# A change to a kernel

A Trainium2 kernel in raw Bass. Each change is traced through the code before it is run; then its result is given, and at the end why.

## The inputs

From the reference program:

~~~python
kernel_name = 'mk_xattn_ffn_d1_seqx_r4_185b08'
~~~

The reference program's inputs, by name, type and shape:

~~~text
x: float32 [8, 512, 256]
ctx_1024: float32 [8, 512, 256]
fside_1xSxS2_0: float32 [1, 512, 512]
mask_BxS2_bk0: bool [8, 512]
L0_xattn_in_proj_w: float32 [768, 256]
L0_xattn_in_proj_b: float32 [768]
L0_xattn_out_proj_w: float32 [256, 256]
L0_xattn_out_proj_b: float32 [256]
L0_ffn_w_gate: float32 [704, 256]
L0_ffn_w_up: float32 [704, 256]
L0_ffn_w_down: float32 [256, 704]
~~~

## The kernel

This version passes the check below. Parts that the changes do not touch are left out, as marked.

~~~python
from contextlib import ExitStack
import concourse.bass as bass
from concourse import mybir
P = 128
F32 = mybir.dt.float32
F32R = mybir.dt.float32r
U32 = mybir.dt.uint32
U8 = mybir.dt.uint8
ALU = mybir.AluOpType
ACT = mybir.ActivationFunctionType
AX = mybir.AxisListType
H, D = 16, 16
# ... lines 13 to 20 left out
def xattn_ffn(nc, x, ctx, bias, mask, w_in, b_in, w_out, b_out, w_gate, w_up, w_down, out):
    B, S, E = x.shape
    I = w_gate.shape[0]
    NT = S // P
    EC = E // P
    SC = S // P
    ROWS = B * NT
# ... lines 28 to 32 left out
    N_OCT = 2 * B
# ... lines 34 to 44 left out
    with cx:
# ... lines 46 to 119 left out
        w_gu_high = stack[:, (2 * N_OCT - 3) % SLOTS, :, :, :].rearrange("p x k s -> p (x k s)")[:, 0:EC * GU].rearrange("p (c n) -> p c n", c=EC)
# ... lines 121 to 166 left out
        psum = cx.enter_context(nc.psum_tensor("psum", [P, 8, 512], F32))
        ps_score, ps_O = psum[:, 0:3, :], psum[:, 6, :]
        ps_T = (psum[:, 3, :], psum[:, 7, :])
        M0, M1 = psum[:, 4, :], psum[:, 5, :]
# ... lines 171 to 233 left out
        def wait(eng, s, value):
            if isinstance(value, int) and value <= 0:
                return
            eng.wait_ge(s, value)
        def batches(eng, body):
            for b in range(B):
# ... lines 240 to 244 left out
        def is_last(b):
            return b == B - 1
        def has_next2(b):
            return b + 2 < B
# ... lines 249 to 251 left out
        def exists(n):
            return 0 <= n < N_OCT
# ... lines 254 to 264 left out
        WEIGHTS_AT = {8: (0, M0), 10: (1, M0), 12: (2, M0), 16: (3, M1), 21: (4, M0), 23: (5, M0), 25: (6, M0), 28: (7, M1),
                      31: (8, M0)}
# ... lines 267 to 272 left out
        def ffn_head(step, *iterations):
            for n in iterations:
                step(n, n % 2)
        def ffn_loop(eng, step, start=-2):
            first, (lo, hi), last = row_tiles(0)
            for n in first:
                if n >= start:
                    step(n, n % 2)
            UNROLL = 6
            assert lo % UNROLL == 0 and (hi - lo) % UNROLL == 0
            with eng.Fori(lo // UNROLL, hi // UNROLL) as group:
                for i in range(UNROLL):
                    step(group * UNROLL + i, i % 2)
            for n in last:
                step(n, n % 2)
        def is_row(n, m):
            return isinstance(n, int) and n == m
        def hT_bank(m):
            return ps_gu if is_row(m, ROWS - 2) else ps_h
        EARLY = 3
        def y_bank(m, par):
            if is_row(m, ROWS - 3):
                return psum[:, 2, 0:E]
            return psum[:, 3, 0:E] if is_row(m, ROWS - 2) else ps_y[:, par, :]
        def live(m):
            return not isinstance(m, int) or 0 <= m < ROWS
# ... lines 299 to 320 left out
        def _(sp):
# ... lines 322 to 389 left out
            def body(b):
# ... lines 391 to 398 left out
                if not last:
# ... lines 400 to 413 left out
                    if not has_next2(b):
                        sp.wait_ge(q_ready, N_OCT)
# ... lines 416 to 420 left out
            def step(n, par):
                m = n - 4
                if live(m):
# ... lines 424 to 426 left out
            ffn_loop(sp, step)
# ... lines 428 to 430 left out
        def _(pool):
# ... lines 432 to 467 left out
            def weights_scale(z):
                pool.wait_ge(gw_max, z + 1)
                wait(pool, gw_q, z - 3)
                pool.tensor_scalar(w_s[:, z % 4, :], w_am[:, z % 4, :], -1.0 / 6.0, -MIN_SCALE, ALU.mult, ALU.min)
                pool.tensor_scalar(w_r[:, z % 4, :], w_am[:, z % 4, :], TIE_DOWN / 6.0, MIN_SCALE, ALU.mult, ALU.max).then_inc(gw_scaled, 1)
            def weights_piece(z):
                y = w_piece.rearrange("p (n k) -> p n k", k=BLOCK)
                pool.wait_ge(gw_y, z + 1)
                pool.tensor_tensor(y, y, w_s[:, z % 4, :].unsqueeze(2).to_broadcast([P, WPC // BLOCK, BLOCK]), ALU.mult).then_inc(gw_q, 1)
            pool.memset(stack[:, 0, :, 0:2, :].bitcast(F32), 0.0).then_inc(stack_zero, 1)
            rstd_of(0)
            pool.memset(vv, 0.0).then_inc(const_step, 1)
            pool.wait_ge(const_step, 4)
            for o in range(EC):
                pool.memset(vv[:, o, :, 0:8 * VW].rearrange("p c (h m) -> p c h m", m=VW)[:, :, :, D:VW], 1.0).then_inc(vv_zero, 1)
            pool.memset(w_dnT[:, IC - 1, :], 0.0).then_inc(vv_zero, 1)
            pool.memset(w_piece, 0.0).then_inc(vv_zero, 1)
            for tt in range(NT):
                bias_of(0, tt)
                if tt == 1:
                    rstd_of(1)
            pool.wait_ge(small_in, 48)
            def body(b):
                first, last = is_first(b), is_last(b)
                for S_ in range(2 * STEPS):
                    n, o, s = place(b, S_)
                    for r in range(2):
                        if not by_act(n, s, r):
                            less_max(n, s, r)
                    if S_ in (1, 3) and not first:
                        bias_of(b, 2 + S_ // 2)
                    if S_ in (6, 7, 10, 11) and first:
                        add_bo(0 if S_ < 8 else 1, S_ % 4 - 2)
                    if S_ == 9:
                        move_v(b)
                    if S_ == (19 if first else 10) and has_next2(b):
                        rstd_of(b + 2)
                    if S_ in ((24, 26) if first else (19, 21)) and has_next2(b):
                        add_bo(b + 2, S_ // 26 if first else S_ // 20)
                    if S_ == 26 and not first:
                        rstd2_of(b - 1)
                    if S_ in (29, 31) and not last:
                        bias_of(b + 1, (S_ - 29) // 2)
                    for z in pieces_at(b, S_, 1):
                        weights_scale(z)
                    for z in pieces_at(b, S_, 5):
                        weights_piece(z)
            batches(pool, body)
            def step(n, par):
                m = n - 2
                if not live(m) or is_row(m, ROWS - 1):
                    return
                pool.wait_ge(fhd_ready, m + 1)
                if isinstance(m, int) and m == 0:
                    pool.wait_ge(fgu_ready, 1)
                    pool.memset(f_hq[:, :, I:IC * P], 0.0)
# ... lines 524 to 532 stand in the diff
                act.wait_ge(mask_in, 16 * (b + 1))
                wait(act, bias_ready, 4 * b)
                act.activation(mask_neg, mask_u8[:, :], ACT.Copy, scale=MASKED).then_inc(maskneg_ready, 1)
            def take_tx(bp, i, src):
                act.wait_ge(tx_ready, 2 * bp + i + 1)
                act.activation(xnT[:, i, :], src, ACT.Copy).then_inc(tx_taken, 1)
            def take_tc(bp, i, src):
                act.wait_ge(tc_ready, 2 * bp + i + 1)
                act.activation(ctxT_high[:, i, :], src, ACT.Copy).then_inc(tc_taken, 1)
            def take_q(m, o, src):
                act.wait_ge(q_ready, m + 1)
                if m == 1:
                    act.activation(second[:, 0, :], src, ACT.Identity, bias=b_q4[:, o:o + 1]).then_inc(q_second, 1)
                    return
                wait(act, q_plane, 48 * m)
                act.activation(qh, src, ACT.Identity, bias=b_q4[:, o:o + 1]).then_inc(q_high, 1)
            def take_k(m, o, src):
                act.wait_ge(k_ready, m + 1)
                if m == 1:
                    act.activation(second[:, 1, :], src, ACT.Identity, bias=b_qk[:, EC + o:EC + o + 1]).then_inc(k_second, 1)
                    return
                wait(act, k_plane, 48 * m)
                act.activation(kh, src, ACT.Identity, bias=b_qk[:, EC + o:EC + o + 1]).then_inc(k_high, 1)
            def take_O(n, h):
                act.wait_ge(pv_ready, 4 * n + 2 * h + 2)
                wait(act, ot_ready, 2 * n + h)
                act.activation(O_sb, ps_O, ACT.Copy).then_inc(O_taken, 1)
            def take_oT(m, o, src):
                act.wait_ge(oT_ready, m + 1)
                wait(act, o_ready, m - o)
                act.activation(oT[:, o, :], src, ACT.Copy).then_inc(oT_taken, 1)
            def weights_abs(z):
                act.wait_ge(gw_mul, z + 1)
                wait(act, gw_y, z)
                act.activation(w_abs, w_piece, ACT.Abs, scale=PULL).then_inc(gw_abs, 1)
            def weights_store(z):
                act.wait_ge(gw_q, z + 1)
                act.dma_start(rounded[z], w_piece).then_inc(g_stored, 16)
            def weights_load(z):
                g, m = piece_rows(z)
                dst = w_piece.rearrange("p (c n) -> p c n", c=2)
                wait(act, g_stored, 16 * z)
                if g < 2:
                    w = (w_gate, w_up)[g]
                    full = 1 if two_loads(z) else 2
                    act.dma_start(dst[:, 0:full, :], w[m * P:(m + full) * P, :].rearrange("(c p) e -> p c e", p=P)).then_inc(g_in, 16)
                    if full < 2:
                        act.dma_start(dst[0:ILAST, 1, :], w[(IC - 1) * P:I, :]).then_inc(g_in, 16)
                else:
                    cols = min(2 * P, I - m * P)
                    act.dma_start(dst[:, :, 0:cols], w_down.rearrange("(c p) n -> p c n", p=P)[:, :, m * P:m * P + cols]).then_inc(g_in, 16)
            def take_weights(z, bank):
                act.wait_ge(gwT_ready, z + 1)
                src = bank.rearrange("p (c n) -> p c n", c=2)
                g, m = piece_rows(z)
                if g < 2:
                    act.wait_ge(score_ready, TILES * (N_OCT - 1))
# ... lines 590 to 596 left out
            def exp_tile(n, s, r):
# ... lines 598 to 600 left out
                src = DRAIN_T[2 * (s - STEPS + T_LAG) + r] if n == N_OCT - 1 and s >= STEPS - T_LAG else ps_T[r]
# ... lines 602 to 642 left out
            take_q(1, 1, M0)
# ... lines 644 to 651 left out
            def step(b, S_):
                first, last = is_first(b), is_last(b)
                drain = b == B
                if S_ % 8 == 0:
                    n, o, s = place(b, S_ - 16)
                    if exists(n):
                        take_O(n, s // 8)
                n, o, s = place(b, S_ - T_LAG)
                late = exists(n)
                if late:
                    exp_tile(n, s, 0)
                if not drain:
                    if S_ == (2 if first else 0):
                        take_k(2 * b + 1, 1, M1)
                    if S_ in (6, 7) and not last:
                        take_tx(b + 1, S_ - 6, M0)
                    if S_ == 10 and not last:
                        take_tc(b + 1, 0, M1)
                    if S_ == 12 and not last:
                        take_q(2 * b + 2, 0, M0)
                    if S_ == 12 and not last:
                        take_tc(b + 1, 1, M1)
                    if S_ == 15 and not first:
                        take_oT(2 * b - 1, 1, M0)
                    if S_ == 16 and not last:
                        take_k(2 * b + 2, 0, M1)
                    if S_ == 18 and not last:
                        maskneg(b + 1)
                    if S_ == 28 and not last:
                        take_q(2 * b + 3, 1, M0)
                    if S_ == 30:
                        take_oT(2 * b, 0, M0)
                if last and S_ - 1 in WEIGHTS_AT:
                    take_weights(*WEIGHTS_AT[S_ - 1])
                for z in pieces_at(b, S_, 3):
                    weights_abs(z)
                for z in pieces_at(b, S_, STORE):
                    weights_store(z)
                for z in pieces_at(b, S_, LOAD):
                    if z + 1 < PIECES:
                        weights_load(z + 1)
                if first and S_ == 24:
                    act.wait_ge(vv_zero, EC + 2)
                    weights_load(0)
                if drain and S_ == 0:
                    take_weights(*WEIGHTS_AT[31])
                m, o, s1 = place(b, S_ - 1)
                if exists(m) and by_act(m, s1, 1):
                    less_max(m, s1, 1)
                if first and S_ in (1, 2, 3, 4):
                    normalise_x(1, S_ - 1)
                if late:
                    exp_tile(n, s, 1)
            def body(b):
                for S_ in range(2 * STEPS):
                    step(b, S_)
            def x_norm(m, par):
                if not live(m):
                    return
                if isinstance(m, int) and m == EARLY:
                    act.wait_ge(rstd2_ready, 2)
                    act.wait_ge(mv2_copied, 2)
                    act.wait_ge(biased, 2 * B * TILES)
                if isinstance(m, int) and m == 2 * NT - 1:
                    act.wait_ge(rstd2_ready, B)
                    act.wait_ge(mv2_copied, B)
                wait(act, fxn_ready, m)
                act.activation(f_xc, x1[:, one(m), :].rearrange("p o e -> p (o e)"), ACT.Identity,
                               bias=neg_mean2[:, one(m)]).then_inc(fxc_ready, 1)
                act.wait_ge(fxc_ready, m + 1 - EARLY)
                wait(act, fxy_ready, m - 1)
                act.activation(f_xn[:, par, :], f_xc, ACT.Copy, scale=rstd2[:, one(m)]).then_inc(fxn_ready, 1)
            def x_high(m, par):
                act.wait_ge(fxT_ready, m + 1)
                wait(act, fgu_ready, m - 1)
                act.activation(f_xqT_high[:, par, :, :], ps_x[:, 0:E].rearrange("p (c t) -> p c t", c=EC),
                               ACT.Copy).then_inc(fxT_taken, 1)
            def x_abs(m, par):
                act.wait_ge(fxy_ready, m + 1)
                wait(act, fxd_ready, m)
                act.activation(f_xa, f_xy[:, par, :], ACT.Abs, scale=PULL).then_inc(fxa_ready, 1)
            def take_hT(m, par):
                act.wait_ge(fhT_ready, m + 1)
                wait(act, fdn_ready, m - 1)
                bank = hT_bank(m)
                if is_row(m, ROWS - 1):
                    half = IC // 2 * P
                    act.activation(f_hqT[:, par, 0:IC // 2, :], bank[:, 0:half].rearrange("p (c t) -> p c t", t=P), ACT.Copy).then_inc(fhT_half, 1)
                    act.activation(f_hqT[:, par, IC // 2:IC, :], bank[:, half:IC * P].rearrange("p (c t) -> p c t", t=P), ACT.Copy).then_inc(fhT_taken, 1)
                else:
                    act.activation(f_hqT[:, par, :, :], bank[:, 0:IC * P].rearrange("p (c t) -> p c t", t=P), ACT.Copy).then_inc(fhT_taken, 1)
            def h_abs(m, par):
                act.wait_ge(fhy_ready, m + 1)
                wait(act, fhd_ready, m)
                act.activation(f_ha, f_hy[:, par, :], ACT.Abs, scale=PULL).then_inc(fha_ready, 1)
            def ffn_step(n, par):
                if live(n - 3) and not is_row(n - 3, ROWS - 2):
                    take_hT(n - 3, 1 - par)
                if is_row(n, ROWS):
                    take_hT(ROWS - 2, ROWS % 2)
                x_norm(n + 3, 1 - par)
                m = n
                if live(m):
                    act.wait_ge(fgate_ready, m + 1)
                    wait(act, fh_ready, m - 1)
                    act.activation(f_sil[:, par, :], ps_gu[:, 0:I], ACT.Silu).then_inc(fsil_ready, 1)
                if live(n + 2):
# ... lines 759 to 765 stand in the diff
            x_abs(0, 0)
            for S_ in range(1, T_LAG):
                step(B, S_)
            x_high(0, 0)
# ... lines 770 to 777 stand in the diff
            def layernorm_stats(bp, tiles):
                for tt in tiles:
                    dve.bn_stats(stats[:, tt, :], x1[:, one(bp * NT + tt), :].rearrange("p o e -> p (o e)")).then_inc(stats_step, 1)
                if NT - 1 not in tiles:
                    return
                wait(dve, rstd_ready, bp)
                for tt in range(NT):
                    dve.wait_ge(stats_step, bp * NT + tt + 1)
                    dve.bn_aggr(mean_var[:, tt, :], stats[:, tt, :]).then_inc(meanvar_ready, 1)
            def layernorm_apply(bp, tiles):
                dve.wait_ge(rstd_ready, bp + 1)
                dve.wait_ge(meanvar_ready, 4 * bp + 4)
                wait(dve, tx_ready, 2 * bp)
                for tt in tiles:
                    dve.tensor_scalar(xn[:, tt, :], x1[:, one(bp * NT + tt), :].rearrange("p o e -> p (o e)"), mean_var[:, tt, 0:1],
                                      rstd[:, tt:tt + 1], ALU.subtract, ALU.mult).then_inc(xn_ready, 1)
            def low_q(m, o, bank):
                if m == 1:
                    dve.wait_ge(q_second, 1)
                    wait(dve, q_plane, 48)
                    dve.tensor_copy(qh, second[:, 0, :]).then_inc(q_high, 1)
                    dve.wait_ge(q_high, 2)
                    dve.tensor_tensor(ql, second[:, 0, :], qh.bitcast(F32), ALU.subtract).then_inc(q_low, 1)
                    return
                dve.wait_ge(q_high, m + 1)
                wait(dve, q_plane, 48 * m)
                dve.scalar_tensor_tensor(ql, bank, b_q4[:, o:o + 1], qh.bitcast(F32), ALU.add, ALU.subtract).then_inc(q_low, 1)
            def low_k(m, o, bank):
                if m == 1:
                    dve.wait_ge(k_second, 1)
                    wait(dve, k_plane, 48)
                    dve.tensor_copy(kh, second[:, 1, :]).then_inc(k_high, 1)
                    dve.wait_ge(k_high, 2)
                    dve.tensor_tensor(kl, second[:, 1, :], kh.bitcast(F32), ALU.subtract).then_inc(k_low, 1)
                    return
                dve.wait_ge(k_high, m + 1)
                wait(dve, k_plane, 48 * m)
                dve.scalar_tensor_tensor(kl, bank, b_qk[:, EC + o:EC + o + 1], kh.bitcast(F32), ALU.add, ALU.subtract).then_inc(k_low, 1)
            def low_tc(bp, i, bank):
                dve.wait_ge(tc_taken, 2 * bp + i + 1)
                dve.tensor_tensor(ctxT_low[:, i, :], bank, ctxT_high[:, i, :].bitcast(F32), ALU.subtract).then_inc(tc_low, 1)
            def take_v(b, i, bank):
                dve.wait_ge(v_ready, 2 * b + i + 1)
                wait(dve, pv_ready, 8 * b - 4)
                wait(dve, v_moved, b)
                src = bank.rearrange("p (c o h d) -> p c o h d", c=2, o=EC, d=D)
                dst = vv[:, 0, 2 * i:2 * i + 2, 0:8 * VW].rearrange("p c (h m) -> p c h m", m=VW)[:, :, :, 0:D]
                bv = bv_bc[:, 0:P].rearrange("p (h d) -> p h d", d=D)
                dve.tensor_tensor(dst, src[:, :, 0], bv.unsqueeze(1).to_broadcast([P, 2, 8, D]), ALU.add)
                dve.tensor_copy(v_hold[:, 2 * i:2 * i + 2, :, :], src[:, :, 1]).then_inc(v_taken, 1)
            def normalise(m, o, h, src):
                quad = 2 * m + h
                dve.wait_ge(ot_ready, quad + 1)
                v = src.rearrange("p (t j m) -> p t j m", t=NT, j=4)
                dve.reciprocal(inv_sum[:, :, :], v[:, :, :, D]).then_inc(inv_ready, 1)
                dve.wait_ge(inv_ready, quad + 1)
                col = o * P + h * 4 * D
                dve.tensor_tensor(O_n[:, :, col:col + 4 * D].rearrange("p t (j d) -> p t j d", d=D), v[:, :, :, 0:D],
                                  inv_sum[:, :, :].unsqueeze(3).to_broadcast([P, NT, 4, D]), ALU.mult).then_inc(ot_taken, 1)
            def take_out(b, i, src):
                dve.wait_ge(o_ready, 2 * b + i + 1)
                dve.wait_ge(xbo_ready, 2 * (b + 1))
                rows = x1[:, bass.ds(b * NT + 2 * i, 2), :].rearrange("p t e -> p (t e)")
                dve.tensor_tensor(rows, src, rows, ALU.add).then_inc(o_taken, 1)
# ... lines 842 to 939 left out
            def body(b):
                first, last = is_first(b), is_last(b)
                for S_ in range(2 * STEPS):
                    less_scores(b, S_, 0)
                    if S_ == 5 and first:
                        first_quad_in(dve)
                        low_q(1, 1, M0)
                    if S_ == (6 if first else 1):
                        low_k(2 * b + 1, 1, M1)
                    if S_ == 3 and not first:
                        normalise(2 * b - 1, 1, 0, M1)
                    if S_ in (4, 8):
                        take_v(b, S_ // 4 - 1, (M0, M1)[S_ // 4 - 1])
                    if S_ == (11 if last else 14) and not first:
                        normalise(2 * b - 1, 1, 1, M1 if last else M0)
                    if S_ == 17 and not last:
                        low_k(2 * b + 2, 0, M1)
                    if S_ in (19, 27):
                        normalise(2 * b, 0, S_ // 27, M1)
                    if S_ in (20, 24) and not first:
                        take_out(b - 1, S_ // 24, (M0, M1)[S_ // 24])
                    less_scores(b, S_, 1)
                    if S_ in (12, 28) and not last:
                        low_q(2 * b + 2 + S_ // 28, S_ // 28, M0)
                    if S_ in (10, 12) and not last:
                        low_tc(b + 1, S_ // 12, M1)
                    if has_next2(b):
                        stats_at, apply_at = ((15, 16, 17, 18), (21, 22)) if first else ((5, 6, 7, 9), (14, 15))
                        if b < 2 and S_ == stats_at[0]:
                            dve.wait_ge((x2_in, xrest_in)[b], 16)
                        if S_ in stats_at:
                            layernorm_stats(b + 2, [stats_at.index(S_)])
                        if S_ in apply_at:
                            i = 2 * apply_at.index(S_)
                            layernorm_apply(b + 2, (i, i + 1))
                    if S_ in (21, 25) and not first:
                        out_stats(b - 1, S_ // 25)
                    if last:
                        if S_ - 1 in WEIGHTS_AT:
                            weights_low(*WEIGHTS_AT[S_ - 1])
                    for z in pieces_at(b, S_, 0):
                        weights_max(z)
                    for z in pieces_at(b, S_, 2):
                        weights_over(z)
                    for z in pieces_at(b, S_, 4):
                        weights_round(z)
            batches(dve, body)
            def x_low(m, par):
                dve.wait_ge(fxT_taken, m + 1)
                dve.tensor_tensor(f_xqT_low[:, par, :, :].rearrange("p c t -> p (c t)"), ps_x[:, 0:E],
                                  f_xqT_high[:, par, :, :].rearrange("p c t -> p (c t)").bitcast(F32), ALU.subtract).then_inc(fxlow_ready, 1)
            def round_h_up(m, par):
                dve.wait_ge(fha_ready, m + 1)
                wait(dve, fhq_ready, m)
                dve.scalar_tensor_tensor(f_hu, f_ha, MAGIC, f_hy[:, par, :], ALU.max, ALU.add).then_inc(fhu_ready, 1)
            def round_h_down(m):
                dve.wait_ge(fhu_ready, m + 1)
                dve.scalar_tensor_tensor(f_hu, f_ha, MAGIC, f_hu, ALU.max, ALU.subtract).then_inc(fhd_ready, 1)
            def step(n, par):
                mx, mt, mh, m2, mo = n + 2, n + 1, n - 1, n - 2, n - 4
                lo = 0 if live(mh) else NHB
                hi = NHB + NXB if live(mx) else NHB
                def add_out():
                    dve.wait_ge(fdn_ready, mo + 1)
                    if not (isinstance(mo, int) and mo < 2):
                        dve.wait_ge(stored[par], 8 * (mo - par))
                    dve.tensor_tensor(f_out[:, par, :], y_bank(mo, par), x1[:, one(mo), :].rearrange("p o e -> p (o e)"),
                                      ALU.add).then_inc(fout_ready, 1)
                def over_scale():
                    dve.wait_ge(fr_ready, n + 3)
                    wait(dve, fha_ready, mh - 1)
                    dve.tensor_tensor(blocks(f_hy[:, 1 - par, :]), blocks(f_h), spread(f_r[:, 0:NHB], NHB), ALU.mult).then_inc(fhy_ready, 1)
                tail = isinstance(n, int) and n >= ROWS
                if tail and live(m2):
                    round_h_up(m2, par)
                    round_h_down(m2)
                if is_row(m2, ROWS - 1):
                    dve.wait_ge(fhd_ready, ROWS)
                    wait(dve, fhT_ready, m2 - 1)
                    dve.tensor_tensor(blocks(f_hq[:, par, 0:I]), blocks(f_hu), spread(f_s[:, 1 - par, 0:NHB], NHB), ALU.mult).then_inc(fhq_ready, 1)
                if live(mh):
                    dve.wait_ge(fgu_ready, mh + 1)
                    dve.wait_ge(fsil_ready, mh + 1)
# ... lines 1023 to 1030 stand in the diff
                                      apply_absolute_value=True).then_inc(fxm_ready, 1)
                if live(mh):
                    dve.wait_ge(fh_ready, mh + 1)
                    dve.tensor_reduce(ps_am[:, 0:NHB], blocks(f_h), op=ALU.max, axis=AX.X, apply_absolute_value=True).then_inc(fhm_ready, 1)
                if live(n) and not early:
                    x_low(n, par)
                if live(mt):
                    dve.wait_ge(fxa_ready, mt + 1)
                    dve.scalar_tensor_tensor(f_xt, f_xa, MAGIC, f_xy[:, 1 - par, :], ALU.max, ALU.add).then_inc(fxu_ready, 1)
                if lo < hi:
                    if live(mx):
                        dve.wait_ge(fxm_ready, mx + 1)
                        wait(dve, fxq_ready, mx - 2)
                    if live(mh):
                        dve.wait_ge(fhm_ready, mh + 1)
                        wait(dve, fhq_ready, mh - 1)
                    dve.tensor_scalar(f_s[:, par, lo:hi], ps_am[:, lo:hi], -1.0 / 6.0, -MIN_SCALE, ALU.mult, ALU.min)
                    dve.tensor_scalar(f_r[:, lo:hi], ps_am[:, lo:hi], TIE_DOWN / 6.0, MIN_SCALE, ALU.mult, ALU.max).then_inc(fsr_ready, 1)
                if live(mt):
                    dve.wait_ge(fxu_ready, mt + 1)
                    dve.scalar_tensor_tensor(f_xt, f_xa, MAGIC, f_xt, ALU.max, ALU.subtract).then_inc(fxd_ready, 1)
                if lo < hi:
                    dve.wait_ge(fsr_ready, n + 3)
                    dve.reciprocal(f_r[:, lo:hi], f_r[:, lo:hi]).then_inc(fr_ready, 1)
                if live(mt):
                    dve.wait_ge(fxd_ready, mt + 1)
                    wait(dve, fxT_ready, mt - 1)
                    dve.tensor_tensor(blocks(f_xq[:, 1 - par, :]), blocks(f_xt), spread(f_s[:, 1 - par, NHB:NHB + NXB], NXB),
                                      ALU.mult).then_inc(fxq_ready, 1)
                if tail and live(mh):
# ... lines 1061 to 1067 stand in the diff
                    wait(dve, fxu_ready, mx)
# ... lines 1069 to 1075 stand in the diff
            def x_norm(m, par):
                wait(dve, fxy_ready, m - 1)
                dve.tensor_scalar(f_xn[:, par, :], x1[:, m, :], neg_mean2[:, m:m + 1], rstd2[:, m:m + 1],
                                  ALU.add, ALU.mult).then_inc(fxn_ready, 1)
            dve.wait_ge(biased, 2 * B * TILES)
            dve.wait_ge(rstd2_ready, 1)
            dve.wait_ge(mv2_copied, 1)
            x_norm(0, 0)
            x_norm(1, 1)
            dve.wait_ge(exp_ready, TILES * N_OCT - 2 * T_LAG)
            ffn_head(step, -2)
            x_norm(2, 0)
            weights_low(*WEIGHTS_AT[31])
            ffn_head(step, -1)
# ... lines 1090 to 1106 stand in the diff
                return pe.transpose(out_, in_, ident[:, :])
            def make_tx(bp, i, bank):
                pe.wait_ge(xn_ready, 4 * (bp + 1))
                for tt in range(NT):
                    last = transposes(bank[:, tt * P:(tt + 1) * P], xn[:, tt, i * P:(i + 1) * P])
                last.then_inc(tx_ready, 1)
            def make_tc(bp, i, bank):
                pe.wait_ge(ctx_in, 16 * (bp + 1))
                for tt in range(NT):
                    last = transposes(bank[:, tt * P:(tt + 1) * P], ctx_n[:, tt, i * P:(i + 1) * P])
                last.then_inc(tc_ready, 1)
            def make_qk(which, o, piece, bank, ready):
                if which == 0:
                    h, c = piece // 2, piece % 2
                    cols = slice(h * 2 * P, (h + 1) * 2 * P)
                    last = pe.matmul(bank[:, cols], w_qT[:, c, o * P:(o + 1) * P], xnT[:, c, cols], start=c == 0, stop=c == EC - 1)
                else:
                    for j in ((0, 1), (2,), (3, 4), (5,))[piece]:
                        c = j // 3
                        w, y = ((w_kv_high, ctxT_high), (w_kv_high, ctxT_low), (w_kv_low, ctxT_high))[j % 3]
                        last = pe.matmul(bank, w[:, c, o * P:(o + 1) * P], y[:, c, :], start=j == 0, stop=j == 5)
                if piece == 3:
                    last.then_inc(ready, 1)
            def make_v(i, piece, bank):
                x, c = piece // 2, piece % 2
                s = 2 * i + x
                for j in range(3):
                    y, w = ((ctxT_high, w_kv_high), (ctxT_high, w_kv_low), (ctxT_low, w_kv_high))[j]
                    last = pe.matmul(bank[:, x * E:(x + 1) * E], y[:, c, s * P:(s + 1) * P], w[:, c, E:2 * E],
                                     start=c == 0 and j == 0, stop=c == EC - 1 and j == 2)
                if piece == 3:
                    last.then_inc(v_ready, 1)
            def make_ot(quad, bank):
                pe.wait_ge(O_taken, quad + 1)
                for tt in range(NT):
                    last = transposes(bank[:, tt * P:(tt + 1) * P], O_sb[:, tt * P:(tt + 1) * P])
                last.then_inc(ot_ready, 1)
            def make_oT(m, o, bank):
                pe.wait_ge(ot_taken, 2 * m + 2)
                for tt in range(NT):
                    last = transposes(bank[:, tt * P:(tt + 1) * P], O_n[:, tt, o * P:(o + 1) * P])
                last.then_inc(oT_ready, 1)
            def make_out(i, piece, bank):
                x, c = piece // 2, piece % 2
                tt = 2 * i + x
                last = pe.matmul(bank[:, x * E:(x + 1) * E], oT[:, c, tt * P:(tt + 1) * P], w_outT[:, c, :],
                                 start=c == 0, stop=c == EC - 1)
                if piece == 3:
                    last.then_inc(o_ready, 1)
            def make_weights(z, bank):
                pe.wait_ge(gT_in[z % 6], 16 * (z // 6 + 1))
                nat = w_slot[:, z % 6, :].rearrange("p (c n) -> p c n", c=2)
                g, m = piece_rows(z)
                for c in range(2):
                    for i in range(2):
                        rows = min(P, I - (m + i) * P)
# ... lines 1163 to 1185 left out
            def transpose_tile(b, S_, r):
# ... lines 1187 to 1191 left out
                if b == B:
                    i = 2 * S_ + r
                    bank = DRAIN_T[i]
                    if i < 3:
                        pe.wait_ge(biased, 2 * TILES * B - (3, 1, 0)[i])
# ... lines 1197 to 1227 left out
            def heavy(b, S_, pos):
                first, last = is_first(b), is_last(b)
                w, piece = S_ // 4, S_ % 4
                if w == 3:
# ... lines 1232 to 1236 left out
                    make_qk(1, 0, piece, M1, k_ready)
# ... lines 1238 to 1240 left out
                if w == 0:
# ... lines 1242 to 1248 left out
                    make_v(0, piece, M0)
                elif w == 1:
# ... lines 1251 to 1255 left out
                    make_v(1, piece, M1)
                elif w == 2 and not last:
                    if piece == 0:
                        pe.wait_ge(tx_taken, 2 * b + 4)
                    make_qk(0, 0, piece, M0, q_ready)
                elif w == 4 and not first:
                    if piece == 0:
                        pe.wait_ge(oT_taken, 2 * b)
                    make_out(0, piece, M0)
                elif w == 5 and not first:
                    if piece == 0:
                        pe.wait_ge(ot_taken, 4 * b + 1)
                    make_out(1, piece, M1)
                elif w == 6 and not last:
# ... lines 1270 to 1274 left out
                    make_qk(0, 1, piece, M0, q_ready)
                elif w == 7 and not last:
                    if piece == 0:
                        pe.wait_ge(ot_taken, 4 * b + 2)
                    make_qk(1, 1, piece, M1, k_ready)
            def light(b, S_):
                first, last = is_first(b), is_last(b)
                if S_ == 1 and first:
                    for piece in range(4):
                        make_qk(1, 1, piece, M1, k_ready)
# ... lines 1285 to 1287 left out
                if S_ == 2 and not first:
                    pe.wait_ge(k_low, 2 * b + 2)
                    make_ot(4 * b - 2, M1)
                if S_ in (5, 6) and not last:
# ... lines 1292 to 1295 left out
                    make_tx(b + 1, S_ - 5, M0)
                if S_ == 9 and not last:
                    pe.wait_ge(v_taken, 2 * b + 2)
                    make_tc(b + 1, 0, M1)
                if S_ == 11 and not last:
                    pe.wait_ge(tc_low, 2 * b + 3)
                    make_tc(b + 1, 1, M1)
                if S_ == (10 if last else 13) and not first:
# ... lines 1304 to 1307 left out
                    make_ot(4 * b - 1, M1 if last else M0)
                if S_ == 14 and not first:
                    if last:
                        weights_free(2)
                    make_oT(2 * b - 1, 1, M0)
                if S_ == 18:
# ... lines 1314 to 1317 left out
                    make_ot(4 * b, M1)
                if S_ == 26:
# ... lines 1320 to 1323 left out
                    make_ot(4 * b + 1, M1)
                if S_ == 29:
# ... lines 1326 to 1329 left out
                    make_oT(2 * b, 0, M0)
                if last and S_ in WEIGHTS_AT:
                    z, bank = WEIGHTS_AT[S_]
                    if z == 0:
                        pe.wait_ge(v_taken, 2 * B - 1)
                    elif z == 3:
                        pe.wait_ge(ot_taken, 4 * B - 4)
                    elif z == 4:
                        pe.wait_ge(o_taken, 2 * B - 3)
                    elif z == 7:
                        pe.wait_ge(ot_taken, 4 * B - 2)
                    elif z == 8:
                        pe.wait_ge(oT_taken, N_OCT - 1)
# ... lines 1343 to 1392 left out
            for piece in range(4):
                make_qk(0, 1, piece, M0, q_ready)
# ... lines 1395 to 1407 left out
            def x_transposes(m, par):
                if not live(m):
# ... lines 1410 to 1415 left out
            def h_transposes(m, par):
                pe.wait_ge(fhq_ready, m + 1)
                wait(pe, fhT_taken, m - 1 if is_row(m, ROWS - 2) else m)
                for c in range(IC):
                    last = transposes(hT_bank(m)[:, c * P:(c + 1) * P], f_hq[:, par, c * P:(c + 1) * P])
                last.then_inc(fhT_ready, 1)
            def ffn_step(n, par):
                m = n - 3
                if live(m) and not is_row(m, ROWS - 2):
                    if isinstance(m, int) and m == 0:
                        pe.wait_ge(o_taken, 2 * B)
                    h_transposes(m, 1 - par)
                if is_row(n, ROWS):
                    pe.wait_ge(fh_ready, ROWS)
                    h_transposes(ROWS - 2, ROWS % 2)
                m = n
                if live(m):
                    pe.wait_ge(fxlow_ready, m + 1)
                    wait(pe, fh_ready, m)
                    for c0 in range(0, GU, 512):
                        c1 = min(c0 + 512, GU)
                        for c in range(EC):
                            pe.matmul(ps_gu[:, c0:c1], f_xqT_high[:, par, c, :], w_gu_high[:, c, c0:c1], start=c == 0, stop=False)
                            pe.matmul(ps_gu[:, c0:c1], f_xqT_high[:, par, c, :], w_gu_low[:, c, c0:c1], start=False, stop=False)
                            last = pe.matmul(ps_gu[:, c0:c1], f_xqT_low[:, par, c, :], w_gu_high[:, c, c0:c1], start=False, stop=c == EC - 1)
                        if c0 < I <= c1:
                            last.then_inc(fgate_ready, 1)
                    last.then_inc(fgu_ready, 1)
                x_transposes(n + 1, 1 - par)
                def down(m, chunks):
                    for c in chunks:
                        last = pe.matmul(y_bank(m, 1 - par), f_hqT[:, 1 - par, c, :], w_dnT[:, c, :],
                                         start=c == 0, stop=c == IC - 1)
                    return last
                if live(n - 3):
                    if is_row(n - 3, ROWS - 1):
                        pe.wait_ge(fhT_half, 1)
                    else:
                        pe.wait_ge(fhT_taken, n - 2)
                    if is_row(n - 3, ROWS - 1):
                        pe.wait_ge(fout_ready, ROWS - 3)
                    elif not (is_row(n - 3, ROWS - 3) or is_row(n - 3, ROWS - 2)):
                        wait(pe, fout_ready, n - 3)
                    down(n - 3, range(0, IC // 2))
                if live(n - 3):
                    if is_row(n - 3, ROWS - 1):
                        pe.wait_ge(fhT_taken, n - 2)
                    down(n - 3, range(IC // 2, IC)).then_inc(fdn_ready, 1)
            batches(pe, body)
            for S_ in range(T_LAG):
                for r in range(2):
                    transpose_tile(B, S_, r)
                if S_ == 2:
                    weights_free(7)
                    make_ot(4 * B - 2, M1)
            x_transposes(0, 0)
            for S_ in range(T_LAG):
                values(B, S_)
            for S_ in range(T_LAG, V_LAG):
                values(B, S_)
            weights_free(PIECES - 1)
# ... lines 1477 to 1488 stand in the diff
    import numpy as _np
    import concourse.bacc as _bacc
    from concourse import mybir as _mybir
    from concourse.bass_utils import run_bass_kernel_spmd as _run
    nc = _bacc.Bacc("TRN2", target_bir_lowering=False, num_devices=1)
    arrays, args = {}, []
    for name in _INS:
        a = _np.ascontiguousarray(inputs[name])
        arrays[f"in_{name}_dram"] = a
        args.append(nc.dram_tensor(f"in_{name}_dram", a.shape, _mybir.dt.from_np(a.dtype), kind="ExternalInput").ap())
    shape = inputs['x'].shape
    args.append(nc.dram_tensor("out_0_dram", shape, _mybir.dt.float32, kind="ExternalOutput").ap())
    xattn_ffn(nc, *args)
    r = _run(nc, [arrays], core_ids=[0])
    return r.results[0]["out_0_dram"]
~~~

## The check

Each version is built for the chip and then run in the instruction-level simulator with its race detector on. The run must end, and the outputs must be finite and agree with the reference within bounds. A version can fail by a data race, a semaphore race, a deadlock, NaN or inf, wrong values, a read of memory that it has not written, or a refusal by the build. The simulator fills memory that was never written with NaN and refuses most reads of bytes that still belong to an earlier tile.

## Change 1, to the kernel above

~~~diff
--- before.py
+++ after.py
@@ -524,9 +524,9 @@
                 wait(pool, fhT_ready, m - 1)
                 pool.tensor_tensor(blocks(f_hq[:, par, 0:I]), blocks(f_hu), spread(f_s[:, 1 - par, 0:NHB], NHB),
                                    ALU.mult).then_inc(fhq_ready, 1)
-            ffn_head(step, 2, 3)
+            ffn_head(step, 2, 3, 4, 5)
             rstd2_of(B - 1)
-            ffn_loop(pool, step, 4)
+            ffn_loop(pool, step, 6)
         @block.scalar
         def _(act):
             def maskneg(b):
@@ -759,7 +759,9 @@
                     x_abs(n + 2, par)
                 if live(n + 1):
                     x_high(n + 1, 1 - par)
-                if live(n - 1) and not is_row(n, 1):
+                if is_row(n, 1):
+                    take_oT(N_OCT - 1, 1, M0)
+                if live(n - 1):
                     h_abs(n - 1, 1 - par)
             batches(act, body)
             step(B, 0)
@@ -770,8 +772,6 @@
             x_abs(1, 1)
             take_O(N_OCT - 1, 1)
             ffn_head(ffn_step, 0)
-            take_oT(N_OCT - 1, 1, M0)
-            h_abs(0, 0)
             ffn_loop(act, ffn_step, 1)
         @block.vector
         def _(dve):
@@ -1023,8 +1023,10 @@
                     wait(dve, fhy_ready, mh)
                     dve.tensor_tensor(f_h, f_sil[:, 1 - par, :], ps_gu[:, I:2 * I], ALU.mult).then_inc(fh_ready, 1)
                 early = isinstance(n, int) and n < 4
-                if early and n >= 2:
+                if early and n >= 1:
                     x_low(n, par)
+                if is_row(n, 1):
+                    normalise(N_OCT - 1, 1, 1, M1)
                 if live(mx):
                     dve.wait_ge(fxn_ready, mx + 1)
                     dve.tensor_reduce(ps_am[:, NHB:NHB + NXB], blocks(f_xn[:, par, :]), op=ALU.max, axis=AX.X,
@@ -1061,7 +1063,7 @@
                     over_scale()
                 if live(mo):
                     add_out()
-                if live(m2) and not tail and not is_row(m2, 0):
+                if live(m2) and not tail:
                     round_h_up(m2, par)
                 if live(mx):
                     dve.wait_ge(fr_ready, n + 3)
@@ -1069,7 +1071,7 @@
                     wait(dve, fxa_ready, mx)
                     dve.tensor_tensor(blocks(f_xy[:, par, :]), blocks(f_xn[:, par, :]), spread(f_r[:, NHB:NHB + NXB], NXB),
                                       ALU.mult).then_inc(fxy_ready, 1)
-                if live(m2) and not tail and not is_row(m2, 0):
+                if live(m2) and not tail:
                     round_h_down(m2)
                 if live(mh) and not tail:
                     over_scale()
@@ -1090,17 +1092,14 @@
             normalise(N_OCT - 1, 1, 0, M1)
             x_low(0, 0)
             ffn_head(step, 0)
-            normalise(N_OCT - 1, 1, 1, M1)
-            x_low(1, 1)
-            ffn_head(step, 1)
-            take_out(B - 1, 0, M0)
-            round_h_up(0, 0)
-            round_h_down(0)
-            take_out(B - 1, 1, M1)
-            ffn_head(step, 2)
+            ffn_head(step, 1, 2)
+            for i in range(2):
+                take_out(B - 1, i, (M0, M1)[i])
+            ffn_head(step, 3)
             for i in range(2):
                 out_stats(B - 1, i)
-            ffn_loop(dve, step, 3)
+                ffn_head(step, 4 + i)
+            ffn_loop(dve, step, 6)
         @block.tensor
         def _(pe):
             def transposes(out_, in_):
@@ -1477,12 +1476,13 @@
             ffn_head(ffn_step, 0)
             pe.wait_ge(ot_taken, 4 * B - 1)
             make_ot(4 * B - 1, M1)
+            ffn_head(ffn_step, 1)
             make_oT(N_OCT - 1, 1, M0)
             pe.wait_ge(oT_taken, N_OCT)
             for i in range(2):
                 for piece in range(4):
                     make_out(i, piece, (M0, M1)[i])
-            ffn_loop(pe, ffn_step, 1)
+            ffn_loop(pe, ffn_step, 2)
 _INS = ['x', 'ctx_1024', 'fside_1xSxS2_0', 'mask_BxS2_bk0', 'L0_xattn_in_proj_w', 'L0_xattn_in_proj_b',
         'L0_xattn_out_proj_w', 'L0_xattn_out_proj_b', 'L0_ffn_w_gate', 'L0_ffn_w_up', 'L0_ffn_w_down']
 def kernel(**inputs):
~~~

### Trace

1. Hunks in order.
- Pool tail: the head becomes steps 2, 3, 4, 5, then `rstd2_of(B - 1)`, then the loop from 6 (was 2, 3, then the loop from 4). Touches `fhd_ready`, `fhq_ready`, `rstd2_ready`.
- ACT `ffn_step`: `take_oT(N_OCT - 1, 1, M0)` moves inside n = 1, before `h_abs(0)`. Bank 4, `oT_taken`, `fha_ready`.
- ACT tail: the two separate calls are removed.
- DVE `step`: `x_low(1)` and `normalise(N_OCT - 1, 1, 1, M1)` move inside n = 1. Bank 5, `ot_taken`, `fxlow_ready`.
- DVE `step`, two hunks: `round_h_up(0)` and `round_h_down(0)` lose their exception and run inside step 2.
- DVE tail: steps 1, 2, both `take_out`, step 3, `out_stats` 0, step 4, `out_stats` 1, step 5, loop from 6.
- PE tail: `ffn_step(1)` moves before `make_oT` and `make_out`; the loop starts at 2.

2. Sizes. `make_tx` fills a 512-column bank with NT tiles of 128, and `layernorm_stats` increments NT times against `4 * bp + 4`, so NT = 4 and ROWS = 4B. ACT at m == EARLY = 3 waits `rstd2_ready` 2. In the unchanged kernel, were B = 2, that wait in `ffn_step(0)` would need Pool's last call, which sits behind later rows; so B > 2 and ROWS >= 12. Rows 0 to 8 are ordinary live rows.

3. Are the loop starts consistent? `ffn_loop` runs the `first` values that are at least `start`, then the device loop from `lo`, a multiple of 6. The range from `row_tiles` is in left-out lines. Earlier starts of 3 and 4 put `lo` at 6 or more, so heads up to 5 followed by start 6 neither repeat nor skip a row. Row numbers up to 5 are Python integers on every engine.

4. Is PE `ffn_step(1)` satisfied before `make_oT`? It waits `fxlow_ready` 2 and `fh_ready` 1. DVE step 1 has mh = 0, issues `f_h` with `.then_inc(fh_ready, 1)`, then `x_low(1)`. `x_low(1)` waits `fxT_taken` 2, from ACT `x_high(1)` in `ffn_step(0)`, whose transposes come from PE `ffn_step(0)`. Those waits can be met.

5. DVE `normalise(N_OCT - 1, 1, 1, M1)` has quad = 2(2B-1)+1 = 4B-1 and waits `ot_ready` 4B. PE issues `make_ot(4B - 1, M1)` after `ffn_step(0)` and before `ffn_step(1)`, and waits only `ot_taken` 4B-1, which comes from the earlier DVE `normalise(N_OCT - 1, 1, 0, M1)`, plus `O_taken` 4B from ACT `take_O(N_OCT - 1, 1)` before `ffn_head`. No cycle there.

6. ACT `ffn_step(1)`: silu waits `fgate_ready` 2 (PE step 1). `x_abs(3)` waits `fxy_ready` 4 (DVE step 1, mx = 3). `x_high(2)` waits `fxT_ready` 3, from PE `x_transposes(2)` at the end of `ffn_step(1)`. `take_oT` waits `oT_ready` N_OCT, from PE `make_oT` right after, which waits `ot_taken` 4B from step 5. Then `h_abs(0)` waits `fhy_ready` 1, from `over_scale` at the end of DVE step 1. PE then gets `oT_taken` N_OCT and runs `make_out`. This order drains.

7. DVE step 2 with row 0's rounding inside: `round_h_up(0)` waits `fha_ready` 1, from step 6. `mx` = 4 needs `fxn_ready` 5, from ACT `x_norm(4)` in `ffn_step(1)`. mh = 1 needs `fgu_ready` 2 and `fsil_ready` 2, both from steps numbered 1. The following `take_out` calls wait on `o_ready` 2B-1 and 2B, which PE posts before its step 2. `take_out` posts `o_taken` up to 2B, which PE needs at row n = 3, where m = 0 waits `o_taken` 2B. Closed.

8. DVE steps 3 and 4 need `fxn_ready` 6 and 7, from ACT `x_norm(5)` in step 2 and `x_norm(6)` in step 3. Neither is the special row. They post `fhd_ready` 2 and 3 (rows 1 and 2).

9. Pool now. `step(n)` has m = n - 2 and `pool.wait_ge(fhd_ready, m + 1)`. Steps 2, 3, 4 wait 1, 2, 3; DVE supplies these in its steps 2, 3, 4. Step 5 has m = 3 and waits `fhd_ready` 4. The only increments of `fhd_ready` are in `round_h_down`, so the fourth comes from `round_h_down(3)`, in DVE step 5 (m2 = 3).

10. What precedes that in DVE step 5? mx = 7, live: `dve.wait_ge(fxn_ready, mx + 1)`, that is 8, sits before the `tensor_reduce` and ahead of `round_h_up(m2, par)`. DVE produced `fxn_ready` increments 1 to 3 with its own `x_norm(0..2)`; ACT produces the rest in order from row 3. The eighth is ACT `x_norm(7)`.

11. ACT `x_norm(7)` is called from `ffn_step(4)` through `x_norm(n + 3, 1 - par)`, with an integer m = 7 = 2 * NT - 1. It therefore runs `act.wait_ge(rstd2_ready, B)` before its activations. Who brings `rstd2_ready` to B? Pool's body calls `rstd2_of(b - 1)` at S_ == 26 for b = 1 to B-1, which is B-1 calls. The waits of 1, 2 and B fit one increment per call, though the helper's body is left out. The B-th is the tail call `rstd2_of(B - 1)`, now placed after Pool step 5.

12. Could the other order save it? Pool step 5 waits `fhd_ready` 4; DVE step 5 waits `fxn_ready` 8 first; ACT `ffn_step(4)` waits `rstd2_ready` B; that comes after Pool step 5 in Pool's own stream. A sequencer does not go past a wait in its stream. In the previous version Pool waited only `fhd_ready` 2 before `rstd2_of`, supplied by DVE step 3 with mx = 5, so the ring was open. It is closed now on every schedule. `out_stats(B - 1, 1)` before DVE step 5 does not help, because Pool never reaches its consumer.

13. Remaining places: `take_oT` reads bank 4 behind `oT_ready`, and `make_out` overwrites it behind `oT_taken`. `make_out(1)` overwrites bank 5 only after `make_oT`'s wait `ot_taken` 4B. The locations of `ps_gu` and `ps_x` are left out, so a bank overlap with `ffn_step(1)` cannot be judged. No printed line shows a race.

14. Weighing: the ring Pool step 5, DVE step 5, ACT `x_norm(7)`, Pool `rstd2_of(B - 1)` is certain, and no other fault appears ahead of it. The forecast is a hang.

Verdict before the run: it deadlocks (chance of passing: 3 in 100).

### Result

The version deadlocked.

~~~text
DeadlockException: Deadlock detected!
simulate(): machine quiescent with 5 timeline(s) still parked — deadlock:
  Core 0: ACT waits for PL, PL waits for DVE, DVE waits for ACT.
  The program has branches, so an instruction said to be still to come may never run.
  Core 0: ACT is stuck at I-4114 (EventSemaphore, just before kernel.py:719): rstd2_ready (Sem189) is 7 and must be >= 8. PL I-1609 (TensorTensor, kernel.py:447) would add 1, but comes 3 instructions after I-1604, where PL is stuck.
  Core 0: PL is stuck at I-1604 (EventSemaphore, just before kernel.py:525): fhd_ready (Sem230) is 3 and must be >= 4. DVE I-7256 (TensorScalarPtr, kernel.py:997) would add 1, but comes 19 instructions after I-7223, where DVE is stuck; 16 more instructions would add to it.
  Core 0: DVE is stuck at I-7223 (EventSemaphore, just before kernel.py:1024): fsil_ready (Sem222) is 4 and must be >= 5. ACT I-4121 (Activation, kernel.py:757) would add 1, but comes 5 instructions after I-4114, where ACT is stuck; 15 more instructions would add to it.
  Core 0: SP is stuck at I-566 (EventSemaphore, just before kernel.py:426): fout_ready (Sem236) is 1 and must be >= 2. DVE I-7247 (TensorTensor, kernel.py:1006) would add 1, but comes 14 instructions after I-7223, where DVE is stuck; 18 more instructions would add to it.
  Core 0: PE is stuck at I-14448 (EventSemaphore, just before kernel.py:1437): fxlow_ready (Sem219) is 5 and must be >= 6. DVE I-7230 (TensorTensor, kernel.py:989) would add 1, but comes 4 instructions after I-7223, where DVE is stuck; 14 more instructions would add to it.
~~~

## Trying a fix

Steps 11 and 12 found the ring: ACT needs `rstd2_ready` 8 but has 7, and Pool step 5 needs `fhd_ready` 4 but has 3. DVE step 5 stops sooner than traced, at `fsil_ready` 5, also posted by ACT `ffn_step(4)`. `rstd2_of(B - 1)` must precede Pool step 5.

~~~diff
--- before.py
+++ after.py
@@ -525,6 +525,7 @@
                 pool.tensor_tensor(blocks(f_hq[:, par, 0:I]), blocks(f_hu), spread(f_s[:, 1 - par, 0:NHB], NHB),
                                    ALU.mult).then_inc(fhq_ready, 1)
-            ffn_head(step, 2, 3, 4, 5)
+            ffn_head(step, 2, 3, 4)
             rstd2_of(B - 1)
+            ffn_head(step, 5)
             ffn_loop(pool, step, 6)
         @block.scalar
~~~

Pool step 4 needs only `fhd_ready` 3, from DVE step 4, which is supplied without `x_norm(7)`. DVE then runs `out_stats(B - 1, 1)`, the likely input of `rstd2_of`, so the eighth `rstd2_ready` can arrive before Pool step 5. Row order is unchanged and the loop still starts at 6. The remaining risk is a hidden wait in the left-out helpers, or a race in the later rows that the hang kept from running; both look small. Chance of passing: 90 in 100.

The patched version passed the check.

The pass confirms that the ring is open: the patch cures the fault and keeps the other hunks. Pool step 5 now stands behind `rstd2_of(B - 1)`, the small part given up; after step 3, the old place, would by the printed lines do too. "must precede Pool step 5" holds only while ACT's wait stays at row 7. "needs only `fhd_ready` 3" omits `wait(pool, fhT_ready, m - 1)`, here 1. The forecast's input of `rstd2_of` is a guess; no chip ran this.

## Why change 1 failed

The deciding rule comes from the code and the message: an engine does not pass an unmet wait in its own stream. Before the change, Pool asked for no rounding later than row 1's ahead of `rstd2_of(B - 1)`, and that rounding needs nothing that ACT issues after its wait at row 7. A chip would hang too; the Trainium skill's page on debugging hangs lists unsatisfiable waits as a cause.

The trace in hindsight. Step 11 decided it, finding ACT's wait for B at row 7 and its increment behind Pool's step 5. Step 12 errs in "DVE step 5 waits `fxn_ready` 8 first": the block for mh = 4 comes earlier, with its waits for `fgu_ready` and `fsil_ready`, and DVE is stuck on the latter. Step 10 missed that wait. Step 11's count of B-1 earlier increments rested on the left-out body of `rstd2_of`; the printed message settles it. Step 3 rested on left-out `row_tiles`; the patched version keeps every loop start and passed, which supports it. The bank doubt of step 13 rested on left-out lines; the patched version passed with the race detector on, and no race showed there.

To carry over. When a producer call is moved behind more steps of a software pipeline, find every wait that needs its increment and check that the added steps need nothing, directly or through another engine, that the waiting engine issues after that wait.
